# A change to a kernel

A Trainium2 kernel in raw Bass. Each change is traced through the code before it is run; then its result is given, and at the end why.

## The inputs

From the reference program:

~~~python
kernel_name = 'mk_gnn_resnorm_d4_gnn_r8_6d6cba'
~~~

The reference program's inputs, by name, type and shape:

~~~text
x: float32 [6250, 128]
src: int32 [106250]
dst: int32 [106250]
edge_attr_16: float32 [106250, 16]
edge_attr_4: float32 [106250, 4]
edge_attr_64: float32 [106250, 64]
node_vec1: float32 [6250, 1]
L0_gnn_Wl0: float32 [128, 256]
L0_gnn_bl0: float32 [256]
L0_gnn_Wr0: float32 [128, 256]
L0_gnn_g0: float32 [256]
L0_gnn_b0: float32 [256]
L0_gnn_Wl1: float32 [256, 256]
L0_gnn_bl1: float32 [256]
L0_gnn_Wr1: float32 [256, 256]
L0_gnn_g1: float32 [256]
L0_gnn_b1: float32 [256]
L0_gnn_Wp: float32 [256, 128]
L0_gnn_bp: float32 [128]
L2_gnn_W_sc0: float32 [32, 32]
L2_gnn_W_sc1: float32 [32, 32]
L2_gnn_W_l1_0: float32 [32, 32]
L2_gnn_W_l1_1: float32 [32, 32]
L2_gnn_W_fc1: float32 [64, 64]
L2_gnn_W_fc2: float32 [64, 128]
L2_gnn_W_l2_A0: float32 [32, 32]
L2_gnn_W_l2_B0: float32 [32, 32]
L2_gnn_W_l2_C1: float32 [32, 32]
L2_gnn_W_l2_D1: float32 [32, 32]
L2_gnn_W_l3_A: float32 [32, 1]
L2_gnn_W_l3_B: float32 [32, 1]
L3_gnn_W_ep: float32 [16, 16]
L3_gnn_b_ep: float32 [16]
L3_gnn_W_lin: float32 [128, 128]
L3_gnn_W_edge: float32 [16, 128]
L3_gnn_att_src: float32 [4, 32]
L3_gnn_att_dst: float32 [4, 32]
L3_gnn_att_edge: float32 [4, 32]
L3_gnn_bias: float32 [128]
L3_gnn_ln_g: float32 [128]
L3_gnn_ln_b: float32 [128]
~~~

## The kernel

This version passes the check below. Parts that the changes do not touch are left out, as marked.

~~~python
from contextlib import ExitStack
import numpy as np
import concourse.bass as bass
from concourse import mybir
F32 = mybir.dt.float32
I32 = mybir.dt.int32
BF16 = mybir.dt.bfloat16
ALU = mybir.AluOpType
ACT = mybir.ActivationFunctionType
AX_X = mybir.AxisListType.X
P = 128
N = 6250
E = 106250
D = 128
TILES = -(-N // P)
NP = TILES * P
ETILES = -(-E // P)
# ... lines 18 to 23 left out
SLOTS = 2 * U
CREDIT = 4 * U
BODIES = -(-(ETILES + TILES) // U)
STEPS = BODIES * U
EROWS = 7 * P
EP = EROWS * P
# ... lines 30 to 33 left out
EB = 1024
EBP = BODIES * EB
RUN = 32
EF = 5
G = 7
GROUPS = TILES // G
R = 4
CBODY = RUN // R
MAXB = E // R + 2
XW = 132
HW = 136
BIG = 1.0e30
# ... lines 46 to 51 stand in the diff
    def __init__(self, nc, ctx, prefix=""):
        self.nc, self.prefix, self.taken = nc, prefix, []
        ctx.callback(self.clear)
    def clear(self):
# ... lines 56 to 60 left out
class Chain:
    def __init__(self, eng, sem, base=0, took=None):
        self.eng, self.sem, self.base, self.n, self.took = eng, sem, base, 0, took
    def put(self, ins):
        ins.then_inc(self.sem, 1)
        self.n += 1
    def sync(self):
        self.eng.wait_ge(self.sem, self.base + self.n)
        if self.took is not None:
            self.eng.sem_inc(self.took, 1)
    def __call__(self, ins):
        self.put(ins)
        self.sync()
def build(nc, a, out):
    ctx = ExitStack()
    def dram(name, shape, dt=F32):
        return nc.dram_tensor(name, shape, dt).ap()
    with ctx:
        def sb(name, shape, dt=F32, where=ctx):
            return where.enter_context(nc.sbuf_tensor(name, shape, dt))
# ... lines 81 to 97 left out
        s = {
            "srcS": sb("srcS", [P, EROWS], I32),
            "dstS": sb("dstS", [P, EROWS]),
            "iota": sb("iota", [P, P]),
            "ident": sb("ident", [P, P]),
            "ones": sb("ones", [P, P]),
            "part": sb("part", [P, 1]),
            "eighth": sb("eighth", [P, 8]),
            "stepE": sb("stepE", [1, EROWS], I32),
            "stepT": sb("stepT", [1, EROWS // 4], I32),
            "rank": sb("rank_i", [P, TILES], I32),
            "sval": sb("sval", [P, TILES, 4], I32),
            "perm": sb("perm", [P, TILES], I32),
# ... lines 111 to 116 stand in the diff
        moebius(nc, a, t, s)
        equivariant(nc, a, t, s)
        gat(nc, a, t, s, out)
    return nc
def eights(eng, work):
    with eng.Fori(0, BODIES // 4) as i:
# ... lines 123 to 141 left out
    return dve.tensor_tensor(onehot[:, 4 * half:4 * half + 4], broadcast(s["iota"][:], four, 1),
                             broadcast(s["dstS"][:, bass.ds(4 * b, 4)], four, 2), ALU.is_equal)
def setup(nc, a, t, s):
    with ExitStack() as ctx:
        def sb(name, shape, dt=F32):
            return ctx.enter_context(nc.sbuf_tensor(name, shape, dt))
        sem = Semaphores(nc, ctx)
# ... lines 149 to 156 left out
        junk = sb("junk", [P, ETILES + 1])
# ... lines 158 to 208 left out
        own = sem("setup_dve")
# ... lines 210 to 228 left out
        block = ctx.enter_context(nc.Block())
        @block.sync
        def _(sp):
# ... lines 232 to 260 left out
        def _(pool):
# ... lines 262 to 280 left out
        def _(pe):
# ... lines 282 to 303 left out
        def _(dve):
# ... lines 305 to 311 left out
            do.put(dve.tensor_copy(s["iota"][:], iota_i[:]))
            do.put(dve.tensor_copy(part_f[:], part_i[:]))
            do(dve.tensor_copy(step_f[:], step_i[:]))
            do.put(dve.tensor_scalar(tri[:], s["iota"][:], part_f[:], None, ALU.is_gt))
# ... lines 316 to 340 left out
            for i in range(TILES):
                do(dve.tensor_scalar(junk[:, 0:P], drow[:, i, :], node_f[:, i:i + 1], 0.0, ALU.is_lt, ALU.add,
                                     accum_out=cnt[:, i:i + 1]))
# ... lines 344 to 350 left out
            do(dve.tensor_tensor(bnd[:], bnd_i[:], s["iota"][0:1, 0:TILES], ALU.add))
# ... lines 352 to 379 left out
            do(dve.tensor_tensor(oh[:], broadcast(s["iota"][:], [P, TILES, P], 1), broadcast(key[:], [P, TILES, P], 2), ALU.is_equal))
# ... lines 381 to 388 left out
            for b in range(-(-TILES // 4)):
                tiles = slice(4 * b, min(4 * b + 4, TILES))
# ... lines 391 to 400 left out
class LayerNorm:
    def __init__(self, ctx, nc, new_sem, name):
        sb = lambda n, shape: ctx.enter_context(nc.sbuf_tensor(f"{name}_ln_{n}", shape, F32))
        sem = lambda n: new_sem(f"ln_{n}")
        self.stats, self.mv = sb("stats", [P, G, 6]), sb("mv", [P, G, 2])
        self.var, self.std, self.junk = sb("var", [P, G]), sb("std", [P, G]), sb("junk", [P, D])
        self.own, self.var_ready, self.std_ready = sem("own"), sem("var_ready"), sem("std_ready")
        self.free, self.ready, self.took = sem("free"), sem("ready"), sem("took")
# ... lines 409 to 417 left out
    def group(self, dve, g, v, out, sumsq=False):
        per_group = 3 * G + 1 + G * sumsq
        do = Chain(dve, self.own, g * per_group)
        rows = [v[:, bass.ds(g * G + u, 1)].rearrange("p o d -> p (o d)") for u in range(G)]
# ... lines 422 to 436 left out
        if sumsq:
            for u in range(G):
                do(dve.tensor_tensor_reduce(out=self.junk[:], in0=out(g, u)[:, 0:D], in1=out(g, u)[:, 0:D],
                                            scale=1.0, scalar=0.0, op0=ALU.mult, op1=ALU.add,
                                            accum_out=out(g, u)[:, D:D + 1]))
        dve.sem_inc(self.ready, 1)
        assert do.n == per_group
def sage(nc, a, t, s):
    with ExitStack() as ctx:
        yT = ctx.enter_context(nc.sbuf_tensor("yT", [P, 2, NP], F32))
# ... lines 447 to 449 left out
def sage_layer(nc, a, t, s, yT, rcb, layer):
    W = (D, HID)[layer]
    KB = W // P
    with ExitStack() as ctx:
        def sb(name, shape, dt=F32):
            return ctx.enter_context(nc.sbuf_tensor(f"{name}{layer}", shape, dt))
        sem = Semaphores(nc, ctx, f"sage{layer}_")
        ps = ctx.enter_context(nc.psum_tensor(f"ps{layer}", [P, 8, 512], F32))
        agg = sb("agg", [P, KB, NP])
        rows = sb("rows", [P, SLOTS, 3 * W], BF16)
# ... lines 460 to 470 left out
        scale = sb("scale", [P, 2])
        shift = sb("shift", [P, 2])
        if layer == 0:
# ... lines 474 to 486 left out
            own = xT[:].unsqueeze(1)
        else:
# ... lines 489 to 493 left out
            x1 = sb("x1row", [P, G, XW])
            own = yT
            sback = sb("sback", [P, TILES, 4], I32)
            dmax = sb("dmax", [P, TILES])
# ... lines 498 to 500 left out
        took = sem("took")
        gathered = [sem(f"gathered{u}_") for u in range(SLOTS)]
# ... lines 503 to 518 left out
        stored = [sem(f"stored{u}_") for u in range(G)]
        x_in = [sem(f"x_in{u}_") for u in range(G)]
        w1d_zero = sem("w1d_zero")
        w_in = sem("w_in")
        es_in = [sem(f"es_in{b}_") for b in range(BUFS)]
        e4_ready = sem("e4_ready")
        h_psum, h_ready, w_psum, w_ready = sem("h_psum"), sem("h_ready"), sem("w_psum"), sem("w_ready")
        w_out = [sem(f"w_out{b}_") for b in range(BUFS)]
        ea_in = [sem(f"ea_in{b}_") for b in range(BUFS)]
# ... lines 528 to 530 left out
        erow_ready = sem("erow_ready")
        erow_out = [sem(f"erow_out{b}_") for b in range(BUFS)]
        wa_ready = sem("wa_ready")
        wa_own = sem("wa_own")
# ... lines 535 to 540 stand in the diff
        def _(sp):
            if layer:
                sp.sem_inc(ln.free, 1)
                sp.dma_start(sback[:], t["srt"].rearrange("(t p) f -> p t f", p=P)).then_inc(sorted_in, 16)
            sp.wait_ge(w1d_zero, 2)
            for h in range(2):
                half = slice(64 * h, 64 * h + 64)
                sp.dma_start(w1d[half, half], a["L2_gnn_W_fc1"]).then_inc(w_in, 16)
# ... lines 549 to 553 left out
            def store_w(k, h):
                sp.wait_ge(w_ready, k + 2)
                sp.sem_inc(took, 1)
                sp.wait_ge(e4_ready, k + 1)
                sp.sem_inc(took, 1)
# ... lines 559 to 620 left out
        def _(pool):
            table = t["xs"] if layer == 0 else t["ys"]
            for n in range(STEPS):
                if n % 4 == 0 and n >= SLOTS:
                    pool.wait_ge(step_done, n + 4 + CREDIT - SLOTS)
                pool.indirect_dma_start(rows[:, n % SLOTS, :], None, table,
                                        bass.IndirectOffsetOnAxis(ap=s["srcS"][:, n:n + 1], axis=0)).then_inc(gathered[n % SLOTS], 16)
            if layer == 0:
                for n in range(TILES):
                    pool.indirect_dma_start(t["srt"][:, :], bass.IndirectOffsetOnAxis(ap=s["rank"][:, n:n + 1], axis=0),
                                            s["sval"][:, n, :], None).then_inc(sorted_out, 16)
                pool.wait_ge(sorted_out, 16 * TILES)
# ... lines 633 to 638 stand in the diff
                act.wait_ge(h_psum, k + 1)
                act.activation(hT[:], ps[:, 5, 0:2 * P], ACT.Silu, scale=1.0 / 8).then_inc(h_ready, 1)
                act.wait_ge(w_psum, k + 1)
                if not isinstance(i, int) or i > 0:
                    act.wait_ge(w_out[h], 16 * i)
                act.activation(wrow[:, h, :, 0:D], ps[:, 7, :].rearrange("p (n d) -> p n d", n=WB), ACT.Copy,
                               scale=SILU_NORM / 8).then_inc(w_ready, 1)
# ... lines 646 to 655 left out
            act.activation(scale[:], scale[:], ACT.Sqrt).then_inc(std_ready, 1)
# ... lines 657 to 667 left out
        def _(pe):
# ... lines 669 to 671 left out
            def steps(k, i, h, lo, hi):
                for u in range(lo, hi):
# ... lines 674 to 679 left out
                    for f in range(KB):
                        for part in range(3):
                            at = part * W + f * P
# ... lines 683 to 686 left out
            def group(k, i, h):
# ... lines 688 to 738 left out
        def _(dve):
# ... lines 740 to 743 left out
            if layer == 0:
# ... lines 745 to 747 left out
                do(dve.tensor_reduce(wa1[:], wedge[:].rearrange("p (h c) -> p h c", h=4), AX_X, ALU.add))
# ... lines 749 to 752 left out
                dve.sem_inc(erow_ready, 1)
            if layer:
                do = Chain(dve, order_own)
# ... lines 756 to 761 stand in the diff
            dve.memset(agg[:], 0.0).then_inc(agg_zero, 1)
            dve.wait_ge(agg_zero, 1)
            dve.sem_inc(added, 4)
            def add(k, u, tile):
# ... lines 766 to 768 left out
                into = agg[:, :, bass.ds(tile * P, P)]
                dve.tensor_tensor(into, into, ps[:, u % 4, 0:W].rearrange("p (k n) -> p k n", n=P),
                                  ALU.add).then_inc(added, 1)
            def compare(b, half):
                dve.wait_ge(step_done, 4 * b + 4 + CREDIT - U)
                one_hot(dve, s, onehot, b, half).then_inc(onehot_ready, 1)
            def group(k, i, h):
                last = isinstance(k, int) and k == BODIES - 1
                later = not isinstance(i, int) or i > 0
                for u in range(U):
                    if u % 4 == 0:
                        tiles = node_tiles(dve, s, 2 * k + u // 4)
# ... lines 781 to 792 left out
                if layer == 0:
# ... lines 794 to 798 left out
                    dve.tensor_copy(erow[:, h, :, 0], ea[:, h, P:SIDE16].bitcast(I32)).then_inc(erow_ready, 1)
            compare(0, 0)
            fours(dve, group)
            do = Chain(dve, stats_own)
# ... lines 803 to 805 left out
                do.put(dve.tensor_tensor(agg[:, k], agg[:, k], rcb[:], ALU.mult))
            do.sync()
            dve.sem_inc(agg_ready, 1)
# ... lines 809 to 815 stand in the diff
                    do(dve.tensor_scalar(grow_i[:, 1], grow_i[:, 0], bits, None, ALU.logical_shift_right))
                    do(dve.tensor_copy(grow[:, 2], grow_i[:, 1]))
                    do(dve.tensor_tensor_scan(grow[:, 3], s["ones"][0:1, 0:GROUPS], grow[:, 2], 0.0, ALU.mult, ALU.add))
                    do(dve.tensor_tensor(grow[:, 4], grow[:, 3], grow[:, 2], ALU.subtract))
                    do.put(dve.tensor_copy(s["rounds"][:, 2 * n], grow[:, 2]))
                    do(dve.tensor_copy(s["rounds"][:, 2 * n + 1], grow[:, 4]))
                do = Chain(dve, stats_own, KB)
# ... lines 823 to 856 left out
class Rounds:
    def __init__(self, ctx, nc, sem, s, name, edge_table, table, width, fields):
        sb = lambda n, shape, dt=F32: ctx.enter_context(nc.sbuf_tensor(f"{name}_{n}", shape, dt))
        self.name, self.s, self.edge_table, self.table, self.fields = name, s, edge_table, table, fields
        self.at = sb("at", [P, G])
# ... lines 862 to 864 left out
        self.idx = sb("idx", [P, R, G], I32)
        self.rows = sb("rows", [P, R, G, width])
        self.pool_group, self.pool_chunk, self.pool_round = sem("pool_group"), sem("pool_chunk"), sem("pool_round")
        self.raw_in = sem("raw_in")
        self.raw_free, self.edges_ready = sem("raw_free"), sem("edges_ready")
        self.round_done, self.took = sem("round_done"), sem("took")
        self.gathered = [sem(f"gathered{r}") for r in range(R)]
    def group(self, eng, g):
        return [eng.value_load(self.s["rounds"][0:1, n, bass.ds(g, 1)], min_val=0, max_val=MAXB) for n in range(4)]
    def bodies(self, eng, limit, c, q):
        eng.reg_alu(limit, c * CBODY + CBODY, q, ALU.min)
        return c * CBODY, eng.snap(limit).with_bounds(min_val=0, max_val=MAXB)
    def gather(self, pool):
        limit = pool.alloc_register(f"{self.name}_chunk_end")
        with pool.Fori(0, GROUPS) as g:
            q, q_before, chunks, c_before = self.group(pool, g)
            do = Chain(pool, self.pool_group, g, self.took)
            do(pool.tensor_copy(self.at[:], self.s["sptr"][:, bass.ds(g * G, G)]))
            with pool.Fori(0, chunks) as c:
# ... lines 884 to 896 left out
                lo, hi = self.bodies(pool, limit, c, q)
                with pool.Fori(lo, hi) as j:
                    place = pool.snap((j - lo) * R).with_bounds(min_val=0, max_val=RUN - R)
                    for r in range(R):
                        n = (q_before + j) * R + r + 1
                        pool.wait_ge(self.round_done, n)
                        pool.sem_inc(self.took, 1)
                        if r % 2 == 0:
# ... lines 905 to 907 left out
                            pool.wait_ge(self.pool_round, (q_before + j) * (R // 2) + r // 2 + 1)
                            pool.sem_inc(self.took, 1)
                        for u in range(G):
                            pool.indirect_dma_start(
                                self.rows[:, r, u, :], None, self.table,
                                bass.IndirectOffsetOnAxis(ap=self.idx[:, r, u:u + 1], axis=0)).then_inc(self.gathered[r], 16)
    def unpack(self, dve, ci):
        dve.wait_ge(self.raw_in, (ci + 1) * (16 * G))
# ... lines 916 to 965 stand in the diff
                pool.indirect_dma_start(t["x2"][:, :], bass.IndirectOffsetOnAxis(ap=s["perm"][:, n:n + 1], axis=0),
                                        fold[:, n, :], None).then_inc(scattered, 16)
# ... lines 968 to 1098 stand in the diff
                for u in range(G):
                    n = g * G + u
                    do.put(dve.tensor_tensor_reduce(out=junk[:, u], in0=fold[:, n], in1=fold[:, n], scale=1.0, scalar=0.0,
                                                    op0=ALU.mult, op1=ALU.add, accum_out=arg[:, n:n + 1]))
                    do.put(dve.tensor_tensor_reduce(out=junk[:, G + u], in0=fold[:, n], in1=xd[:, n, 0:D], scale=1.0, scalar=0.0,
                                                    op0=ALU.mult, op1=ALU.add, accum_out=xy[:, n:n + 1]))
# ... lines 1105 to 1144 left out
def equivariant(nc, a, t, s):
    MC = 320
    with ExitStack() as ctx:
        def sb(name, shape, dt=F32):
            return ctx.enter_context(nc.sbuf_tensor(f"eq_{name}", shape, dt))
        sem = Semaphores(nc, ctx, "eq_")
# ... lines 1151 to 1165 left out
        m2 = sb("m2", [P, 3, D + 1])
# ... lines 1167 to 1173 left out
        own = sem("own")
# ... lines 1175 to 1178 left out
        gathered = [sem(f"gathered{u}") for u in range(SLOTS)]
# ... lines 1180 to 1184 left out
        block = ctx.enter_context(nc.Block())
        @block.sync
        def _(sp):
# ... lines 1188 to 1200 left out
            for d in range(3):
                at = 32 + 32 * d
# ... lines 1203 to 1206 left out
                n, at = ((1, 96), (2, 0), (2, 32))[d]
# ... lines 1208 to 1216 left out
            with sp.Fori(0, QUADS // 4) as i:
                for r in range(4):
                    q = 4 * i + r
                    tiles = node_tiles(sp, s, q)
# ... lines 1221 to 1235 left out
        def _(pool):
            pool.wait_ge(f_all, 1)
            for n in range(STEPS):
                q = n // 4
                if n % 4 == 0 and q >= 4:
                    pool.wait_ge(msg_ready, q - 3 + 2)
                pool.indirect_dma_start(frow[:, n % SLOTS, :], None, t["f"],
                                        bass.IndirectOffsetOnAxis(ap=s["srcS"][:, n:n + 1], axis=0)).then_inc(gathered[n % SLOTS], 16)
        @block.scalar
        def _(act):
            act.sem_inc(pb_ready, 4)
            with act.Fori(0, QUADS // 4) as i:
                for r in range(4):
                    act.wait_ge(msg_ready, 4 * i + r + 1)
                    for u in range(4):
                        slot = 4 * r + u
                        act.wait_ge(w_row_in[slot], 16 * i + 16)
                        for f in range(4):
                            lo = 0 if f == 0 else 64
# ... lines 1255 to 1262 left out
        def _(pe):
# ... lines 1264 to 1315 left out
            do(dve.tensor_scalar(rowscale[:], s["part"][:], 32.0, 1.0 / 3.0 ** 0.5 - 1.0, ALU.is_ge, ALU.mult))
# ... lines 1317 to 1362 left out
            def turn(i, r, ahead):
                q = 4 * i + r
                nxt, nr = q + 2, (r + 2) % 4
                tiles = node_tiles(dve, s, q)
                for u in range(4):
                    add(q, r, u, tiles[u])
                    if ahead and u < 3:
                        message(u, nxt, i + (r + 2) // 4, nr)
                if ahead:
                    one_hots(nxt, nr)
# ... lines 1373 to 1428 left out
def gat(nc, a, t, s, out):
    NEG = 0.2
    heads, cols = 4, D // 4
    with ExitStack() as ctx:
        def sb(name, shape, dt=F32):
            return ctx.enter_context(nc.sbuf_tensor(f"gt_{name}", shape, dt))
        sem = Semaphores(nc, ctx, "gt_")
# ... lines 1436 to 1444 left out
        rd = Rounds(ctx, nc, sem, s, "gt", t["edge"], t["h"], HW, EF)
# ... lines 1446 to 1453 left out
        den = sb("den", [P, G, heads])
        acc = sb("acc", [P, G, D])
        prod = sb("prod", [P, 2, G, D])
        valid = sb("valid", [P, 2, G])
        limit_ = sb("limit", [P, 2, G])
        dg = sb("dg", [P, G])
        rdeg = sb("rdeg", [P, G])
        kk = sb("kk", [P, 2])
        x_in, w_in, own = sem("x_in"), sem("w_in"), sem("own")
        xt_psum, xt_ready, h_psum, h_ready = sem("xt_psum"), sem("xt_ready"), sem("h_psum"), sem("h_ready")
        w_ready, h_out, nodes_in = sem("w_ready"), sem("h_out"), sem("nodes_in")
        grp, bod, end = sem("group_own"), sem("body_own"), sem("end_own")
        below_ready, ex_ready = sem("below_ready"), sem("ex_ready")
        scattered = sem("scattered")
        block = ctx.enter_context(nc.Block())
        H_OUT = 16 * (2 * GROUPS + 1)
        @block.sync
        def _(sp):
            sp.dma_start(x3[:], t["x3"].rearrange("(t p) d -> p t d", p=P)).then_inc(x_in, 16)
            sp.dma_start(wc[:, 0:D], a["L3_gnn_W_lin"]).then_inc(w_in, 16)
            for n, name in enumerate(("att_src", "att_dst")):
                sp.dma_start(att[:, n], a["L3_gnn_" + name].rearrange("h c -> (h c)").partition_broadcast(P)).then_inc(w_in, 16)
            for tile, name in ((bias, "bias"), (gain, "ln_g"), (shift, "ln_b")):
                sp.dma_start(tile[:], a["L3_gnn_" + name].partition_broadcast(P)).then_inc(w_in, 16)
            by_group = t["h"].rearrange("(g u p) f -> g p u f", p=P, u=G)
            own_by_group = t["hx"].rearrange("(g u p) f -> g p u f", p=P, u=G)
            sp.wait_ge(x_in, 16)
            sp.dma_start(t["hx"].rearrange("(t p) f -> p t f", p=P)[:, :, HW:HW + D], x3[:]).then_inc(h_out, 16)
            for g in range(GROUPS):
                sp.wait_ge(h_ready, G * (g + 1))
                rows = hrow[:, g * G:(g + 1) * G]
                sp.dma_start(by_group[g], rows).then_inc(h_out, 16)
                sp.dma_start(own_by_group[g][:, :, 0:HW], rows).then_inc(h_out, 16)
        @block.gpsimd
        def _(pool):
            pool.wait_ge(h_out, H_OUT)
            for n in range(TILES):
                pool.indirect_dma_start(own_row[:, n, :], None, t["hx"],
                                        bass.IndirectOffsetOnAxis(ap=s["perm"][:, n:n + 1], axis=0)).then_inc(nodes_in, 16)
            rd.gather(pool)
            for n in range(TILES):
                real = min(P, N - n * P)
                if n % G == 0:
                    pool.wait_ge(ln[1].ready, n // G + 1)
                pool.indirect_dma_start(out[:, :], bass.IndirectOffsetOnAxis(ap=s["perm"][0:real, n:n + 1], axis=0),
                                        res[0:real, n, :], None).then_inc(scattered, 16)
            pool.wait_ge(scattered, 16 * TILES)
        @block.scalar
        def _(act):
            with act.Fori(0, GROUPS) as g:
                q, q_before, chunks, c_before = rd.group(act, g)
                with act.Fori(0, q) as j:
                    for half in range(2):
                        act.wait_ge(below_ready, (q_before + j) * 2 + g + half + 1)
                        act.activation(ex[:], below[:], ACT.Exp).then_inc(ex_ready, 1)
                act.wait_ge(below_ready, (q_before + q) * 2 + g + 1)
                act.activation(ex[:], below[:], ACT.Exp).then_inc(ex_ready, 1)
            with act.Fori(0, GROUPS) as g:
                for k in range(2):
                    ln[k].scalar_group(act, g)
        @block.tensor
        def _(pe):
            pe.wait_ge(x_in, 16)
            def project(n):
                pe.wait_ge(xt_ready, n + 1)
                if n >= 2:
                    pe.wait_ge(h_ready, n - 1)
                pe.matmul(ps[:, 2 + n % 2, 0:HW], xt[:, n % 2], wc[:], start=True, stop=True).then_inc(h_psum, 1)
            for n in range(TILES):
                if n >= 2:
                    pe.wait_ge(xt_ready, n - 1)
                pe.transpose(ps[:, n % 2, 0:P], x3[:, n], s["ident"][:]).then_inc(xt_psum, 1)
                if n == 1:
                    pe.wait_ge(w_ready, 1)
                if n:
                    project(n - 1)
            project(TILES - 1)
# ... lines 1531 to 1565 left out
                do.put(dve.tensor_copy(dg[:], s["sdeg"][:, mine]))
# ... lines 1567 to 1667 left out
    src = pad(v["src"], (EP + EB,))
# ... lines 1669 to 1697 left out
~~~

## The check

Each version is built for the chip and then run in the instruction-level simulator with its race detector on. The run must end, and the outputs must be finite and agree with the reference within bounds. A version can fail by a data race, a semaphore race, a deadlock, NaN or inf, wrong values, a read of memory that it has not written, or a refusal by the build. The simulator fills memory that was never written with NaN and refuses most reads of bytes that still belong to an earlier tile.

## Change 1, to the kernel above

~~~diff
--- before.py
+++ after.py
@@ -46,6 +46,11 @@
 WB = U // 2
 WTILES = 2 * BODIES * WB
 QUADS = STEPS // 4
+SPAN = 48
+SIZES = (2, 7, 8, 10, 9, 13)
+NG = len(SIZES)
+UPTO = tuple(sum(SIZES[:g + 1]) for g in range(NG))
+PART = tuple(slice(UPTO[g] - SIZES[g], UPTO[g]) for g in range(NG))
 WW = D + 4
 SILU_NORM = 1.679
 class Semaphores:
@@ -111,6 +116,17 @@
             "sdeg": sb("sdeg", [P, TILES]),
             "sptr": sb("sptr", [P, TILES]),
             "rounds": sb("rounds", [1, 4, GROUPS], I32),
+            "eptr": sb("eptr", [P, TILES]),
+            "base": sb("base", [P, 1]),
+            "span_deg": sb("span_deg", [P, TILES]),
+            "span_at": sb("span_at", [P, TILES], I32),
+            "span_src": sb("span_src", [P, TILES, SPAN + 2 * NG + 2], I32),
+            "tile_max": sb("tile_max", [1, TILES]),
+            "turns": sb("turns", [1, 2, 8], I32),
+            "spans": sb("spans", [1, 1], I32),
+            "plan": sb("plan", [P, TILES]),
+            "plan_q": sb("plan_q", [1, 4, 8]),
+            "plan_i": sb("plan_i", [1, 2, 8], I32),
         }
         setup(nc, a, t, s)
         sage(nc, a, t, s)
@@ -535,6 +551,7 @@
         sorted_out, sorted_in, order_own = sem("sorted_out"), sem("sorted_in"), sem("order_own")
         deg_ready, dmax_ready = sem("deg_ready"), sem("dmax_ready")
         edge_w_in = sem("edge_w_in")
+        plan_ready, span_in = sem("plan_ready"), sem("span_in")
         block = ctx.enter_context(nc.Block())
         n_in = 16 * 7
         @block.sync
@@ -633,6 +650,10 @@
             else:
                 pool.wait_ge(deg_ready, 1)
                 pool.partition_all_reduce(dmax[:], s["sdeg"][:], P, bass.bass_isa.ReduceOp.max).then_inc(dmax_ready, 1)
+                pool.wait_ge(plan_ready, 1)
+                for n in range(TILES):
+                    span_sources(pool, a, s, n).then_inc(span_in, 16)
+                pool.wait_ge(span_in, 16 * TILES)
         @block.scalar
         def _(act):
             def prepare(k, i, h):
@@ -756,6 +777,10 @@
                 dve.wait_ge(sorted_in, 16)
                 do.put(dve.tensor_copy(s["perm"][:], sback[:, :, 0]))
                 do.put(dve.tensor_scalar(s["sptr"][:], sback[:, :, 1], float(EF), None, ALU.mult))
+                do.put(dve.tensor_copy(s["eptr"][:], sback[:, :, 1]))
+                do.put(dve.memset(s["base"][:], 0.0))
+                do.put(dve.memset(s["plan_q"][:], 0.0))
+                do.put(dve.memset(s["span_src"][:], 0))
                 do(dve.tensor_copy(s["sdeg"][:], sback[:, :, 2]))
                 dve.sem_inc(deg_ready, 1)
                 order_n = do.n
@@ -809,7 +834,11 @@
             if layer:
                 do = Chain(dve, order_own, order_n)
                 dve.wait_ge(dmax_ready, 1)
+                do.put(dve.tensor_copy(s["tile_max"][:], dmax[0:1, :]))
                 do(dve.tensor_reduce(grow[:, 0], dmax[0:1, :].rearrange("o (g t) -> o g t", t=G), AX_X, ALU.max))
+                count_spans(dve, do, s)
+                plan_span(dve, do, s)
+                dve.sem_inc(plan_ready, 1)
                 for n, (extra, bits) in enumerate(((R - 1, 2), (R * CBODY - 1, 5))):
                     do(dve.tensor_scalar(grow[:, 1], grow[:, 0], float(extra), None, ALU.add))
                     do(dve.tensor_copy(grow_i[:, 0], grow[:, 1]))
@@ -916,50 +945,130 @@
         dve.tensor_copy(self.edges[:], self.raw[:, :, :, 0:self.fields]).then_inc(self.edges_ready, 1)
         dve.wait_ge(self.edges_ready, ci + 1)
         dve.sem_inc(self.raw_free, 1)
+def count_spans(dve, do, s):
+    q = s["plan_q"]
+    magic = 1.5 * 2.0 ** 23
+    do(dve.tensor_reduce(q[:, 0, 0:1], s["tile_max"][:], AX_X, ALU.max))
+    do(dve.tensor_scalar(q[:, 0, 0:1], q[:, 0, 0:1], float(SPAN - 1), 1.0 / SPAN, ALU.add, ALU.mult))
+    do(dve.tensor_scalar(q[:, 0, 0:1], q[:, 0, 0:1], 0.5 / SPAN - 0.5, magic, ALU.add, ALU.add))
+    do(dve.tensor_scalar(q[:, 0, 0:1], q[:, 0, 0:1], -magic, 1.0, ALU.add, ALU.max))
+    do(dve.tensor_copy(s["spans"][:], q[:, 0, 0:1]))
+def plan_span(dve, do, s):
+    q, qi, base = s["plan_q"], s["plan_i"], s["base"]
+    do(dve.tensor_scalar(s["span_deg"][:], s["sdeg"][:], base[:], 0.0, ALU.subtract, ALU.max))
+    do.put(dve.tensor_scalar(s["span_deg"][:], s["span_deg"][:], float(SPAN), None, ALU.min))
+    do(dve.tensor_scalar(s["plan"][:], s["eptr"][:], base[:], float(EBP - SPAN), ALU.add, ALU.min))
+    do.put(dve.tensor_copy(s["span_at"][:], s["plan"][:]))
+    for g in range(NG):
+        do.put(dve.tensor_reduce(q[:, 0, g:g + 1], s["tile_max"][:, PART[g]], AX_X, ALU.max))
+    do.sync()
+    do(dve.tensor_scalar(q[:, 0, 0:NG], q[:, 0, 0:NG], base[0:1], 0.0, ALU.subtract, ALU.max))
+    do(dve.tensor_scalar(q[:, 0, 0:NG], q[:, 0, 0:NG], float(SPAN), 1.0, ALU.min, ALU.add))
+    do(dve.tensor_copy(qi[:, 0, 0:NG], q[:, 0, 0:NG]))
+    do(dve.tensor_scalar(qi[:, 1, 0:NG], qi[:, 0, 0:NG], 1, None, ALU.logical_shift_right))
+    do(dve.tensor_copy(q[:, 1, 0:NG], qi[:, 1, 0:NG]))
+    do(dve.tensor_scalar(q[:, 1, 0:NG], q[:, 1, 0:NG], 1.0, None, ALU.max))
+    for g in range(NG - 2, -1, -1):
+        do(dve.scalar_tensor_tensor(q[:, 1, g:g + 1], q[:, 1, g + 1:g + 2], 1.0, q[:, 1, g:g + 1], ALU.add, ALU.max))
+    do(dve.tensor_tensor(q[:, 2, 0:NG], q[:, 2, 0:NG], q[:, 3, 0:NG], ALU.add))
+    do.put(dve.tensor_copy(s["turns"][:, 1, 0:NG], q[:, 2, 0:NG]))
+    do.put(dve.tensor_copy(s["turns"][:, 0, 0:NG], q[:, 1, 0:NG]))
+    do(dve.tensor_copy(q[:, 3, 0:NG], q[:, 1, 0:NG]))
+PLAN_OPS = 4 + NG + 6 + (NG - 1) + 4
+def span_sources(pool, a, s, n):
+    return pool.indirect_dma_start(s["span_src"][:, n, 0:SPAN], None, a["src"].rearrange("(e o) -> e o", o=1),
+                                   bass.IndirectOffsetOnAxis(ap=s["span_at"][:, n:n + 1], axis=0))
+def turn_counts(eng, s):
+    return [eng.value_load(s["turns"][0:1, 0, g:g + 1], min_val=1, max_val=SPAN // 2 + NG - 1) for g in range(NG)]
+def turns_before(eng, s):
+    return [eng.value_load(s["turns"][0:1, 1, g:g + 1], min_val=0, max_val=65535 // (16 * SIZES[g]) - 2 * SPAN) for g in range(NG)]
+def span_count(eng, s):
+    return eng.value_load(s["spans"][0:1, 0:1], min_val=1, max_val=E // SPAN + 2)
 def moebius(nc, a, t, s):
     EPS = 1e-7
-    PARTS = (0, 3, 6)
+    TURN_OPS = 4 * NG + 37
     with ExitStack() as ctx:
         def sb(name, shape, dt=F32):
             return ctx.enter_context(nc.sbuf_tensor(f"mb_{name}", shape, dt))
         sem = Semaphores(nc, ctx, "mb_")
         xd = sb("xd", [P, TILES, XW])
+        rows = sb("rows", [P, 2, TILES, XW])
         fold = sb("fold", [P, TILES, D])
-        cz_all = sb("cz_all", [P, TILES])
-        rd = Rounds(ctx, nc, sem, s, "mb", t["edge"], t["x1"], XW, 1)
+        idx = sb("idx", [P, 2, TILES], I32)
         ln = LayerNorm(ctx, nc, sem, "mb")
-        xg = sb("xg", [P, G, XW])
-        u_ = sb("u", [P, G, D])
-        cz = sb("cz", [P, 2, G])
-        cz1 = sb("cz1", [P, 2, G])
-        cz2 = sb("cz2", [P, 2, G])
-        n2 = sb("n2", [P, G])
-        y2 = sb("y2", [P, G])
-        dg = sb("dg", [P, G])
-        kk = sb("kk", [P, 2])
-        junk = sb("junk", [P, 4 * G, D])
-        dots = sb("dots", [P, 2, G])
-        q_ = sb("q", [P, G])
-        w = [sb(f"w{n}", [P, 2, G]) for n in range(9)]
-        v = [sb(f"v{n}", [P, G]) for n in range(10)]
-        bm = sb("bm", [P, 2, 2, G])
-        gm = sb("gm", [P, G])
-        scaled = sb("scaled", [P, G, D])
+        cz = sb("cz", [P, 2, TILES])
+        cz1 = sb("cz1", [P, 2, TILES])
+        cz2 = sb("cz2", [P, 2, TILES])
+        n2 = sb("n2", [P, TILES])
+        widest = max(SIZES)
+        prod = sb("prod", [P, 2, 2, widest, D])
+        junk = prod[:].rearrange("p a b w d -> p (a b w) d")
+        dots = sb("dots", [P, TILES])
+        q_ = sb("q", [P, TILES])
+        w = [sb(f"w{n}", [P, TILES]) for n in range(9)]
+        v = [sb(f"v{n}", [P, TILES]) for n in range(10)]
+        bm = sb("bm", [P, 2, TILES])
+        gm = sb("gm", [P, TILES])
         z = [sb(f"z{n}", [P, TILES]) for n in range(10)]
         rdeg = sb("rdeg", [P, TILES])
         nodes_in = sem("nodes_in")
-        grp, bod, q_own = sem("group_own"), sem("body_own"), sem("q_own")
-        gm_ready, scaled_ready = sem("gm_ready"), sem("scaled_ready")
+        arrived, go, src_ready, plan_own = sem("arrived"), sem("go"), sem("src_ready"), sem("plan_own")
+        q_own = sem("q_own")
         fin = sem("final_own")
         f_ready, f_back = sem("f_ready"), sem("f_back")
         scattered = sem("scattered")
+        took = sem("took")
+        idx_ready = [sem(f"idx_ready{r}") for r in range(2)]
+        gathered = [[sem(f"gathered{r}_{g}") for g in range(NG)] for r in range(2)]
+        consumed = [[sem(f"consumed{r}_{g}") for g in range(NG)] for r in range(2)]
+        gm_ready = sem("gm_ready")
+        scaled_ready, own = sem("scaled_ready"), sem("own")
+        span_in = sem("span_in")
+        per_span = [*idx_ready, gm_ready, scaled_ready, own]
         block = ctx.enter_context(nc.Block())
+        def phases(turns):
+            for p in reversed(range(NG)):
+                yield p, turns[p + 1] if p + 1 < NG else 0, turns[p]
+        @block.sync
+        def _(sp):
+            for r in range(2):
+                for g in range(NG):
+                    sp.sem_inc(consumed[r][g], 1)
+            with sp.Fori(0, span_count(sp, s)) as c:
+                sp.wait_ge(arrived, 3 * c + 3)
+                sp.sem_inc(took, 1)
+                for x in (*per_span, *consumed[0], *consumed[1]):
+                    sp.sem_clear(x)
+                for r in range(2):
+                    for g in range(NG):
+                        sp.sem_inc(consumed[r][g], 1)
+                sp.sem_inc(go, 1)
         @block.gpsimd
         def _(pool):
+            pool.sem_inc(src_ready, 1)
             for n in range(TILES):
                 pool.indirect_dma_start(xd[:, n, :], None, t["x1"],
                                         bass.IndirectOffsetOnAxis(ap=s["perm"][:, n:n + 1], axis=0)).then_inc(nodes_in, 16)
-            rd.gather(pool)
+            with pool.Fori(0, span_count(pool, s)) as c:
+                for p, lo, hi in phases(turn_counts(pool, s)):
+                    with pool.Fori(lo, hi) as b:
+                        for r in range(2):
+                            pool.wait_ge(idx_ready[r], b + 1)
+                            pool.sem_inc(took, 1)
+                            for g in range(p + 1):
+                                pool.wait_ge(consumed[r][g], b + 1)
+                                pool.sem_inc(took, 1)
+                                for n in range(PART[g].start, PART[g].stop):
+                                    pool.indirect_dma_start(rows[:, r, n, :], None, t["x1"],
+                                                            bass.IndirectOffsetOnAxis(ap=idx[:, r, n:n + 1], axis=0)
+                                                            ).then_inc(gathered[r][g], 16)
+                pool.sem_inc(arrived, 1)
+                pool.wait_ge(go, c + 1)
+                pool.sem_inc(took, 1)
+                for n in range(TILES):
+                    span_sources(pool, a, s, n).then_inc(span_in, 16)
+                pool.wait_ge(span_in, c * (16 * TILES) + 16 * TILES)
+                pool.sem_inc(src_ready, 1)
             for n in range(TILES):
                 if n % G == 0:
                     pool.wait_ge(ln.ready, n // G + 1)
@@ -968,131 +1077,131 @@
             pool.wait_ge(scattered, 16 * TILES)
         @block.scalar
         def _(act):
-            with act.Fori(0, GROUPS) as g:
-                q, q_before, chunks, c_before = rd.group(act, g)
-                with act.Fori(0, q) as j:
-                    for r in range(R):
-                        act.wait_ge(gm_ready, (q_before + j) * R + r + 1)
-                        for u in range(G):
-                            ins = act.activation(scaled[:, u], rd.rows[:, r, u, 0:D], ACT.Copy, scale=gm[:, u:u + 1])
-                            if u in PARTS:
-                                ins.then_inc(scaled_ready, 1)
+            with act.Fori(0, span_count(act, s)) as c:
+                turns, before = turn_counts(act, s), turns_before(act, s)
+                act.wait_ge(src_ready, c + 1)
+                act.sem_inc(took, 1)
+                for r in range(2):
+                    act.copy(idx[:, r, :], s["span_src"][:, :, r]).then_inc(idx_ready[r], 1)
+                for p, lo, hi in phases(turns):
+                    with act.Fori(lo, hi) as b:
+                        for r in range(2):
+                            for g in range(p + 1):
+                                act.wait_ge(gathered[r][g], (before[g] + b + 1) * (16 * SIZES[g]))
+                                act.sem_inc(took, 1)
+                            act.copy(idx[:, r, 0:UPTO[p]],
+                                     s["span_src"][:, 0:UPTO[p], bass.ds(2 * b + (2 + r), 1)].rearrange("p t o -> p (t o)")
+                                     ).then_inc(idx_ready[r], 1)
+                            act.wait_ge(gm_ready, 2 * b + (r + 1))
+                            act.sem_inc(took, 1)
+                            for n in range(UPTO[p]):
+                                act.activation(rows[:, r, n, 0:D], rows[:, r, n, 0:D], ACT.Copy,
+                                               scale=gm[:, n:n + 1]
+                                               ).then_inc(scaled_ready, 1 if n + 1 < UPTO[p] else 1 + TILES - UPTO[p])
+                act.sem_inc(arrived, 1)
+                act.wait_ge(go, c + 1)
+                act.sem_inc(took, 1)
             for n, (function, scale) in enumerate(((ACT.Sqrt, 1.0), (ACT.Ln, 1.0), (ACT.Tanh, 0.5))):
                 act.wait_ge(f_ready, n + 1)
                 act.activation(z[1][:], z[0][:], function, scale=scale).then_inc(f_back, 1)
             ln.scalar(act)
         @block.vector
         def _(dve):
-            limit = dve.alloc_register("mb_chunk_end")
+            do = Chain(dve, q_own)
+            do.put(dve.memset(fold[:], 0.0))
+            do.put(dve.memset(cz[:], 0.0))
+            do(dve.memset(n2[:], 0.0))
             dve.wait_ge(nodes_in, 16 * TILES)
-            dve.sem_inc(rd.raw_free, 1)
-            dve.sem_inc(rd.round_done, R)
-            GROUP_OPS, BODY_OPS = 10, 2 * (32 + 27 + 34)
-            pair = [P, 2, G]
-            with dve.Fori(0, GROUPS) as g:
-                q, q_before, chunks, c_before = rd.group(dve, g)
-                do = Chain(dve, grp, g * GROUP_OPS, rd.took)
-                mine = bass.ds(g * G, G)
-                do.put(dve.tensor_copy(xg[:], xd[:, mine, :]))
-                do.put(dve.tensor_copy(y2[:], xd[:, mine, D]))
-                do.put(dve.tensor_copy(dg[:], s["sdeg"][:, mine]))
-                do.put(dve.memset(u_[:], 0.0))
-                do.put(dve.memset(cz[:], 0.0))
-                do.put(dve.memset(n2[:], 0.0))
-                do.put(dve.memset(kk[:, 0:1], 0.0))
-                do(dve.memset(kk[:, 1:2], 1.0))
-                with dve.Fori(0, chunks) as c:
-                    rd.unpack(dve, c_before + c)
-                    lo, hi = rd.bodies(dve, limit, c, q)
-                    with dve.Fori(lo, hi) as j:
-                        do_b = Chain(dve, bod, (q_before + j) * BODY_OPS)
-                        do_q = Chain(dve, q_own, (q_before + j) * (2 * G))
-                        y2b = y2[:].unsqueeze(1).broadcast_to(pair)
-                        for half in range(2):
-                            rows = rd.rows[:, 2 * half:2 * half + 2]
-                            for r in range(2):
-                                dve.wait_ge(rd.gathered[2 * half + r], (q_before + j + 1) * (16 * G))
-                                for u in range(G):
-                                    do_b.put(dve.tensor_tensor_reduce(
-                                        out=junk[:, r * G + u], in0=rows[:, r, u, 0:D], in1=xg[:, u, 0:D], scale=1.0, scalar=0.0,
-                                        op0=ALU.mult, op1=ALU.add, accum_out=dots[:, r, u:u + 1]))
-                            def fold_dot(do_, r, u):
-                                do_.put(dve.tensor_tensor_reduce(
-                                    out=junk[:, (2 + r) * G + u], in0=rows[:, r, u, 0:D], in1=u_[:, u], scale=1.0, scalar=0.0,
-                                    op0=ALU.mult, op1=ALU.add, accum_out=q_[:, u:u + 1]))
-                            def do_over(ins, tiles):
-                                do_b.put(ins)
-                                for u in tiles:
-                                    fold_dot(do_q, 0, u)
-                                do_b.sync()
-                            t0, an, pr, den, rm, valid, al, nn, m2 = w
-                            xs2 = rows[:, :, :, D]
-                            do_b.put(dve.tensor_tensor(valid[:], dg[:].unsqueeze(1).broadcast_to(pair),
-                                                       kk[:].unsqueeze(2).broadcast_to(pair), ALU.is_gt))
-                            do_over(dve.tensor_tensor(pr[:], xs2, y2b, ALU.mult), (0,))
-                            do_b.put(dve.tensor_scalar(kk[:], kk[:], 2.0, None, ALU.add))
-                            do_over(dve.tensor_scalar(t0[:], dots[:], -2.0, 1.0, ALU.mult, ALU.add), (1,))
-                            do_b.put(dve.tensor_tensor(den[:], pr[:], t0[:], ALU.add))
-                            do_over(dve.tensor_tensor(an[:], t0[:], y2b, ALU.add), (2,))
-                            do_b.put(dve.tensor_scalar(rm[:], den[:], EPS, None, ALU.max))
-                            do_over(dve.scalar_tensor_tensor(nn[:], an[:], -1.0, xs2, ALU.add, ALU.add), ())
-                            do_over(dve.reciprocal(rm[:], rm[:]), (3,))
-                            do_over(dve.tensor_tensor(rm[:], rm[:], valid[:], ALU.mult), (4,))
-                            do_b.put(dve.tensor_tensor(al[:], an[:], rm[:], ALU.mult))
-                            do_b.put(dve.tensor_tensor(m2[:], nn[:], den[:], ALU.mult))
-                            do_over(dve.scalar_tensor_tensor(bm[:, :, 0], xs2, -1.0, rm[:], ALU.add, ALU.mult), (5,))
-                            do_b.put(dve.tensor_tensor(m2[:], m2[:], rm[:], ALU.mult))
-                            do_b.put(dve.tensor_tensor(t0[:], al[:], dots[:], ALU.mult))
-                            do_over(dve.tensor_tensor(an[:], bm[:, :, 0], y2b, ALU.mult), (6,))
-                            do_b.put(dve.tensor_tensor(m2[:], m2[:], rm[:], ALU.mult))
-                            do_b.put(dve.tensor_tensor(bm[:, :, 1], t0[:], an[:], ALU.add))
-                            do_b.sync()
-                            for r in range(2):
-                                n = (q_before + j) * R + 2 * half + r + 1
-                                alr, m2r = al[:, r], m2[:, r]
-                                if r == 0:
-                                    do_q.sync()
-                                else:
-                                    for u in range(G):
-                                        fold_dot(do_b, 1, u)
-                                h1, h2, xy, aa, ww, dd, rr, ap, nb, n2b = v
-                                do_b.put(dve.tensor_tensor(h1[:], cz[:, 0], dots[:, r], ALU.mult))
-                                do_b.put(dve.tensor_tensor(h2[:], cz[:, 1], bm[:, r, 0], ALU.mult))
-                                do_b(dve.tensor_tensor(ww[:], n2[:], m2r, ALU.mult))
-                                do_b(dve.tensor_tensor(h1[:], h1[:], q_[:], ALU.add))
-                                do_b(dve.tensor_tensor(h1[:], h1[:], alr, ALU.mult))
-                                do_b(dve.tensor_tensor(xy[:], h1[:], h2[:], ALU.add))
-                                do_b(dve.tensor_scalar(xy[:], xy[:], 2.0, 1.0, ALU.mult, ALU.add))
-                                do_b.put(dve.tensor_tensor(aa[:], xy[:], m2r, ALU.add))
-                                do_b(dve.tensor_tensor(dd[:], xy[:], ww[:], ALU.add))
-                                do_b(dve.tensor_scalar(rr[:], dd[:], EPS, None, ALU.max))
-                                do_b(dve.reciprocal(rr[:], rr[:]))
-                                do_b.put(dve.scalar_tensor_tensor(nb[:], n2[:], -1.0, rr[:], ALU.add, ALU.mult))
-                                do_b(dve.tensor_tensor(ap[:], aa[:], rr[:], ALU.mult))
-                                dve.scalar_tensor_tensor(gm[:], alr, -1.0, nb[:], ALU.mult, ALU.mult).then_inc(gm_ready, 1)
-                                do_b.put(dve.scalar_tensor_tensor(n2b[:], aa[:], -1.0, n2[:], ALU.add, ALU.add))
-                                do_b.put(dve.tensor_tensor(cz1[:], cz[:], ap[:].unsqueeze(1).broadcast_to(pair), ALU.mult))
-                                do_b(dve.scalar_tensor_tensor(cz2[:], bm[:, r], -1.0, nb[:].unsqueeze(1).broadcast_to(pair),
-                                                              ALU.mult, ALU.mult))
-                                do_b.put(dve.tensor_tensor(n2b[:], n2b[:], dd[:], ALU.mult))
-                                do_b(dve.tensor_tensor(cz[:], cz1[:], cz2[:], ALU.add))
-                                do_b(dve.tensor_tensor(n2b[:], n2b[:], rr[:], ALU.mult))
-                                do_b(dve.tensor_tensor(n2[:], n2b[:], rr[:], ALU.mult))
-                                for u in range(G):
-                                    if u == 0 or u - 1 in PARTS:
-                                        dve.wait_ge(scaled_ready, (n - 1) * len(PARTS) + sum(p < u for p in PARTS) + 1)
-                                    do_b.put(dve.scalar_tensor_tensor(u_[:, u], u_[:, u], ap[:, u:u + 1], scaled[:, u], ALU.mult, ALU.add))
-                                do_b.sync()
-                                dve.sem_inc(rd.round_done, 1)
-                        assert do_b.n == BODY_OPS, do_b.n
-                do.put(dve.tensor_copy(fold[:, mine], u_[:]))
-                do(dve.tensor_copy(cz_all[:, mine], cz[:, 0]))
-                assert do.n == GROUP_OPS, do.n
+            def turn(do, before, p, b, r):
+                T = UPTO[p]
+                n = 0
+                for g in range(p + 1):
+                    part, k = PART[g], SIZES[g]
+                    px, pu = prod[:, g % 2, 0, 0:k], prod[:, g % 2, 1, 0:k]
+                    dve.wait_ge(gathered[r][g], (before[g] + b + 1) * (16 * k))
+                    do.put(dve.tensor_tensor(px, rows[:, r, part, 0:D], xd[:, part, 0:D], ALU.mult))
+                    at = do.n
+                    dve.wait_ge(consumed[1 - r][g], b + (1 + r))
+                    do.put(dve.tensor_tensor(pu, rows[:, r, part, 0:D], fold[:, part], ALU.mult))
+                    dve.wait_ge(do.sem, do.base + at)
+                    do.put(dve.tensor_reduce(dots[:, part], px, AX_X, ALU.add))
+                    dve.wait_ge(do.sem, do.base + at + 1)
+                    do.put(dve.tensor_reduce(q_[:, part], pu, AX_X, ALU.add))
+                do.sync()
+                dt, qq = dots[:, 0:T], q_[:, 0:T]
+                t0, an, pr, den, rm, valid, al, nn, m2 = (x[:, 0:T] for x in w)
+                h1, h2, xy, aa, ww, dd, rr, ap, nb, n2b = (x[:, 0:T] for x in v)
+                b0, b1, cc0, cc1, m = bm[:, 0, 0:T], bm[:, 1, 0:T], cz[:, 0, 0:T], cz[:, 1, 0:T], n2[:, 0:T]
+                xs2, y2 = rows[:, r, 0:T, D], xd[:, 0:T, D]
+                do.put(dve.tensor_scalar(valid, s["span_deg"][:, 0:T], s["iota"][:, bass.ds(2 * b + r, 1)], None, ALU.is_gt))
+                do.put(dve.tensor_scalar(t0, dt, -2.0, 1.0, ALU.mult, ALU.add))
+                do.put(dve.tensor_tensor(pr, xs2, y2, ALU.mult))
+                do(dve.tensor_tensor(h1, cc0, dt, ALU.mult))
+                do.put(dve.tensor_tensor(den, pr, t0, ALU.add))
+                do.put(dve.tensor_tensor(an, t0, y2, ALU.add))
+                do(dve.tensor_tensor(h1, h1, qq, ALU.add))
+                do.put(dve.tensor_scalar(rm, den, EPS, None, ALU.max))
+                do(dve.scalar_tensor_tensor(nn, an, -1.0, xs2, ALU.add, ALU.add))
+                do.put(dve.reciprocal(rm, rm))
+                do(dve.tensor_tensor(m2, nn, den, ALU.mult))
+                do(dve.tensor_tensor(rm, rm, valid, ALU.mult))
+                do.put(dve.tensor_tensor(al, an, rm, ALU.mult))
+                do.put(dve.scalar_tensor_tensor(b0, xs2, -1.0, rm, ALU.add, ALU.mult))
+                do(dve.tensor_tensor(m2, m2, rm, ALU.mult))
+                do.put(dve.tensor_tensor(h1, h1, al, ALU.mult))
+                do.put(dve.tensor_tensor(h2, cc1, b0, ALU.mult))
+                do(dve.tensor_tensor(m2, m2, rm, ALU.mult))
+                do.put(dve.tensor_tensor(xy, h1, h2, ALU.add))
+                do(dve.tensor_tensor(ww, m, m2, ALU.mult))
+                do(dve.tensor_scalar(xy, xy, 2.0, 1.0, ALU.mult, ALU.add))
+                do.put(dve.tensor_tensor(aa, xy, m2, ALU.add))
+                do(dve.tensor_tensor(dd, xy, ww, ALU.add))
+                do.put(dve.tensor_tensor(t0, al, dt, ALU.mult))
+                do(dve.tensor_scalar(rr, dd, EPS, None, ALU.max))
+                do.put(dve.tensor_tensor(an, b0, y2, ALU.mult))
+                do(dve.reciprocal(rr, rr))
+                do.put(dve.scalar_tensor_tensor(nb, m, -1.0, rr, ALU.add, ALU.mult))
+                do(dve.tensor_tensor(ap, aa, rr, ALU.mult))
+                dve.scalar_tensor_tensor(gm[:, 0:T], al, -1.0, nb, ALU.mult, ALU.mult).then_inc(gm_ready, 1)
+                do.put(dve.tensor_tensor(b1, t0, an, ALU.add))
+                do.put(dve.scalar_tensor_tensor(n2b, aa, -1.0, m, ALU.add, ALU.add))
+                do.put(dve.tensor_tensor(cz1[:, :, 0:T], cz[:, :, 0:T], ap.unsqueeze(1).broadcast_to([P, 2, T]), ALU.mult))
+                do.sync()
+                do.put(dve.scalar_tensor_tensor(cz2[:, :, 0:T], bm[:, :, 0:T], -1.0, nb.unsqueeze(1).broadcast_to([P, 2, T]),
+                                                ALU.mult, ALU.mult))
+                do(dve.tensor_tensor(n2b, n2b, dd, ALU.mult))
+                do.put(dve.tensor_tensor(cz[:, :, 0:T], cz1[:, :, 0:T], cz2[:, :, 0:T], ALU.add))
+                do(dve.tensor_tensor(n2b, n2b, rr, ALU.mult))
+                do(dve.tensor_tensor(m, n2b, rr, ALU.mult))
+                for g in range(p + 1):
+                    for n in range(PART[g].start, PART[g].stop):
+                        if n % 2 == 0 or n == PART[g].start:
+                            dve.wait_ge(scaled_ready, b * (2 * TILES) + (r * TILES + min(n + 2 - n % 2, T)))
+                        ins = dve.scalar_tensor_tensor(fold[:, n], fold[:, n], ap[:, n:n + 1], rows[:, r, n, 0:D], ALU.mult, ALU.add)
+                    ins.then_inc(consumed[r][g], 1)
+            with dve.Fori(0, span_count(dve, s)) as c:
+                turns, before = turn_counts(dve, s), turns_before(dve, s)
+                for p, lo, hi in phases(turns):
+                    with dve.Fori(lo, hi) as b:
+                        do = Chain(dve, own, b * (2 * TURN_OPS))
+                        for r in range(2):
+                            turn(do, before, p, b, r)
+                            assert do.n == (r + 1) * TURN_OPS - 4 * (NG - 1 - p), do.n
+                            if p + 1 < NG:
+                                dve.sem_inc(own, 4 * (NG - 1 - p))
+                            do.n = (r + 1) * TURN_OPS
+                do = Chain(dve, plan_own, c * (PLAN_OPS + 1))
+                do(dve.tensor_scalar(s["base"][:], s["base"][:], float(SPAN), None, ALU.add))
+                plan_span(dve, do, s)
+                assert do.n == PLAN_OPS + 1, do.n
+                dve.sem_inc(arrived, 1)
+                dve.wait_ge(go, c + 1)
+                dve.sem_inc(took, 1)
             do = Chain(dve, fin)
             arg, back, nrm, nc_, rn, ff, aa, dd, xy, yy = z
             x2s = xd[:, :, D]
             for n in range(TILES):
-                do.put(dve.scalar_tensor_tensor(fold[:, n], xd[:, n, 0:D], cz_all[:, n:n + 1], fold[:, n], ALU.mult, ALU.add))
+                do.put(dve.scalar_tensor_tensor(fold[:, n], xd[:, n, 0:D], cz[:, 0, n:n + 1], fold[:, n], ALU.mult, ALU.add))
             do(dve.tensor_scalar(rdeg[:], s["sdeg"][:], 1.0, None, ALU.max))
             do.put(dve.reciprocal(rdeg[:], rdeg[:]))
             for g in range(GROUPS):
~~~

### Trace

1. Hunks in order.
   - Constants: `SPAN`=48, `SIZES`, `NG`=6, `UPTO`, `PART`.
   - Persistent SBUF: `eptr`, `base`, `span_deg`, `span_at`, `span_src`, `tile_max`, `turns`, `spans`, `plan`, `plan_q`, `plan_i`.
   - sage layer 1: semaphores `plan_ready` and `span_in`; pool gathers the first span; DVE fills the new buffers, then runs `count_spans` and `plan_span`.
   - New helpers, including `span_sources`, `turn_counts` and `turns_before`.
   - `moebius`: `Rounds` is removed. SP clears per-span semaphores; pool gathers `rows`; ACT makes `idx` and scales `rows` in place; DVE runs `turn`. The final step reads `cz[:, 0]` in place of `cz_all`.

2. Sizes. N=6250 gives TILES=49, and 2+7+8+10+9+13=49. `UPTO`=(2,9,17,27,36,49), so `PART` covers each tile once. `widest`=13, so `junk` is a 52-row view of `prod`; the old `junk` had 28 rows. The final use shown reaches `junk[:, G + u]`, row 13. It fits.

3. Space in `moebius`. `xd` is 25872 bytes, `rows` 51744, `fold` 25088, `prod` 26624, and the small tiles perhaps 10 KB: about 140 KB. The persistent tiles visible are around 30 KB, `span_src` being 49·62·4=12152. That is well under 208 KiB. In sage the growth is about 14 KB; its total cannot be formed because several tile lines are left out.

4. `count_spans`. With max degree d, x=(d+47)/48. Adding 0.5/48-0.5 and rounding through `magic` gives floor(x): 48 gives 1, 49 gives 2. `tile_max` is a `put`, but the following `do(... grow[:, 0] ...)` syncs the whole chain before it is read.

5. `plan_span`. Counted operations: 4, then 6 reduces, 6, 5, 4 = 25; `PLAN_OPS` = 4+6+6+5+4 = 25. With the `base` add it is 26, matching the assert. Each in-place read follows a `do`. `plan_q` was zeroed, so in the first plan `q[:, 2]` becomes 0+0 and `q[:, 3]` takes the turns; the next plan adds them. `turns[:, 1]` is thus the number of earlier bodies.

6. Are the loop bounds legal? Half-turns are (min(48,deg)+1)>>1, at most 24, at least 1. The backward step forces turns[g] ≥ turns[g+1]+1, so every phase runs and the maximum is 29. The largest `idx` read column is 2·28+3=59, inside width 62. Columns 48..61 hold the memset zero, a legal row number. The iota column reaches 57 of 128.

7. Does an invalid turn change anything? With `valid`=0, `rm`, `al`, `b0`, `m2` and `b1` become 0; `xy`=1, `aa`=1, `dd`=1, `ap`=1, and `gm`=0. Then `fold`, `cz` and `n2` keep their values. The overhang columns are identities.

8. Chain count in `turn`. Four per group, then 37 counted scalar-part operations (the `gm` instruction is not in the chain): 4+3+2+3+3+3+5+6+3+5=37. For p=5 that is 61, `TURN_OPS`=4·6+37. For p=0, 41 = 61-20, and `sem_inc(own, 20)` fills the gap after the last `do` has synced.

9. Producer and reader pairs inside `turn`. `den`/`an` wait at `do(h1)`; `rm` and `nn` at `do(nn)`; `al` and `b0` at `do(m2)`; `t0` and `an` before `b1`; `nb` before `gm` by `do(ap)`; `cz2` before `cz` by `do(n2b)`. For `prod`, group g+2 reuses g's buffer. Group g+1 waits for its own `at`, a count that includes both reduces of group g. This closes.

10. `rows` and `fold`, first trips. SP puts 1 in each `consumed`. Body 0, r=0: pool waits 1; DVE waits `consumed[1][g]` ≥ 1, then writes `fold` and increments `consumed[0][g]` to 2. Body 0, r=1: DVE waits `consumed[0][g]` ≥ 0+2, met only by that increment. Body 1, r=0: pool waits 2, so the old slot has been read. The increment sits only on the last `fold` instruction of the group; the Trainium skill calls the VectorE queue strict FIFO and the earlier tiles precede it there.

11. Could ACT overwrite `rows` while DVE still reads them? `gm_ready` is raised after `do.sync()` on the dots and after the last use of `xs2`, whose column D is not scaled. DVE then waits on `scaled_ready`. With T=9, r=0: values 1..8, then +41 to 49; the wait for 9 is met only by the last activation. r=1 starts at 49. `gm` is rewritten only after that full wait.

12. `idx`. Pool waits `idx_ready[r]` ≥ b+1, with one increment at the span start. ACT overwrites `idx[:, r]` for body b+1 after waiting for every active group's `gathered[r][g]` at (before+b+1)·16·SIZES[g]. Groups no longer active finished in earlier phases. `gathered` is not cleared, and `before` carries its history.

13. The clears. SP needs `arrived` ≥ 3c+3; each of three engines adds one and then blocks on `go`, so no engine can supply two. ACT's `sem_inc(arrived, 1)` may precede completion of its last activation, and the last `idx_ready` increment has no waiter. Is it ordered? DVE adds its `arrived` only after its final `scaled_ready` wait and 26 synced plan operations; ACT's queue is FIFO, so the earlier copy is finished. The last `consumed[1][g]` precedes the plan operations on DVE. After the clear SP restores 1 and raises `go`.

14. The same wait chain protects `span_src`, which pool rewrites only after `go`, and `span_at`, written before DVE's `arrived`. `turns` is reloaded by each engine after `go`, and DVE rewrites it only when all bodies are done. ACT's next read waits for `src_ready` ≥ c+1.

15. Bounds of `span_sources`. `span_at` is clipped to EBP-48. The host pads `src` to EP+EB=114688+1024. U is in left-out lines; `BODIES` would be 110 for U=8, giving EBP=112640. Whether a 48-wide destination against an `(e 1)` view reads 48 consecutive entries is builder behaviour not printed; the old index fetch is also left out.

16. Operands. Node numbers and zeros are below 2^24, so they stay exact in `act.copy` on int32 even if it passed through fp32. `iota` with a dynamic column is a `[P, 1]` fp32 scalar. `then_inc(scaled_ready, 1 + TILES - UPTO[p])` exceeds 1 on a compute instruction. The Trainium skill lists compute semaphores as incrementing by 1; whether a larger amount is refused is not shown, so this stays a risk of refusal and not a finding.

17. Removed waits: those of `Rounds` go with its buffers in this block. `gat` keeps its own `Rounds`, and the `rounds` table is still written. The final `fold` step reads `cz[:, 0]` and `fold` after the plan chain has synced past their last writes.

18. Weighing: no certain fault appears. The riskiest access is the in-place scaling of `rows` against gathers and `fold`, closed by `dve.wait_ge(scaled_ready, ...)` and `ins.then_inc(consumed[r][g], 1)`. What remains is the builder's view of the large increment, the wide gather and the unseen sage total. The forecast is a pass.

Verdict before the run: it passes the check (chance of passing: 70 in 100).

### Result

The version passed the check. It also gave the right result on a Trainium2 chip.

## Why change 1 passed

A near version failed with a semaphore race:

~~~text
SemaphoreRace: Activation (I-16090) increments semaphore 144:mb_scaled_ready from 722 to 735 and is not ordered after DVE (I-17351)'s wait for it >= 688, which can be met by Activation (I-16054) (incremented it to 687), Activation (I-16055) (incremented it to 688) and also by this update: on hardware the wait may pass after either.
~~~

From that version to this one (the hunks that bear on the fault; 10 others are left out):

~~~diff
--- before.py
+++ after.py
@@ -1091,7 +1097,6 @@
                             for n in range(UPTO[p]):
                                 act.activation(rows[:, r, n, 0:D], rows[:, r, n, 0:D], ACT.Copy,
-                                               scale=gm[:, n:n + 1]).then_inc(scaled_ready, 1)
-                            if p + 1 < NG:
-                                act.sem_inc(scaled_ready, TILES - UPTO[p])
+                                               scale=gm[:, n:n + 1]
+                                               ).then_inc(scaled_ready, 1 if n + 1 < UPTO[p] else 1 + TILES - UPTO[p])
                 act.sem_inc(arrived, 1)
                 act.wait_ge(go, c + 1)
~~~

The place where the near version broke was `scaled_ready`. DVE folds `rows[:, r, n, 0:D]` after waiting for `b * (2 * TILES) + (r * TILES + min(n + 2 - n % 2, T))`, and in every phase but the widest ACT scales fewer than 49 tiles, so the count must be topped up.

The near version did that with a separate `act.sem_inc(scaled_ready, TILES - UPTO[p])`. Its message fits: 688 = 14·49 + 2 is the first fold wait at b=7, r=0. The 36 activations take the count from 686 to 722, and I-16090 adds 13 = 49 - 36, giving 735, so p=4. The message says that update "is not ordered after DVE (I-17351)'s wait for it >= 688". The skill page on PSUM gives the rule: a sequencer-only increment waits for earlier instructions to be dispatched, not completed. The 13 can land early and release folds of unscaled rows.

Here the amount rides on the last activation: `1 if n + 1 < UPTO[p] else 1 + TILES - UPTO[p]`, so it fires on completion. The 10 other hunks that differ are not printed, so what they change or prevent cannot be read here.

The trace in hindsight. The forecast was right. Step 11 decided it: with T=9 the count runs 1 to 8 and the last activation adds 41, giving 49, so a wait for 9 needs that activation. It did not mention why a separate `sem_inc` would fail, but it closed the right line.

Recounted: 25 and 26 plan operations, 37 scalar-part operations, 61 and 41 per turn, column 59 of 62.

The result settles the doubt of step 16 about an increment above 1, that of step 15 about the 48-wide gather, and the sage space total of step 3, for the simulator and the one chip run. Step 15 rested on left-out lines and a guessed U=8; step 3 on unseen tiles.

To carry over. When a semaphore count is padded so that phases of different width keep the same stride, check that the padding rides on the last producing engine instruction, or is otherwise ordered after the increments that the waits count or after those waits. A separate `sem_inc` behind it, with no such order, is not a completion signal and can release waits meant for the earlier instructions.
